# A change to a kernel

A Trainium2 kernel in raw Bass. Each change is traced through the code before it is run; then its result is given, and at the end why.

## The inputs

The reference program's inputs, by name, type and shape:

~~~text
x: float32 [4, 512, 512]
cond_2048: float32 [4, 512]
pos_BxS: int32 [4, 512]
mask_1x1xSxS_ff0: float32 [1, 1, 512, 512]
L0_cond_Wqkv: float32 [1536, 512]
L0_cond_q_bias: float32 [512]
L0_cond_v_bias: float32 [512]
L0_cond_scale_mul_log: float32 [1, 16, 1, 1]
L0_cond_Wproj: float32 [512, 512]
L0_cond_bproj: float32 [512]
L0_cond_Wada: float32 [3072, 512]
L0_cond_bada: float32 [3072]
L0_cond_Wfc1: float32 [2048, 512]
L0_cond_bfc1: float32 [2048]
L0_cond_Wfc2: float32 [512, 2048]
L0_cond_bfc2: float32 [512]
L1_cond_W_ada: float32 [1024, 512]
L1_cond_b_ada: float32 [1024]
L1_cond_Wq: float32 [512, 512]
L1_cond_Wkd: float32 [128, 512]
L1_cond_Wku: float32 [128, 128]
L1_cond_Wvu: float32 [128, 128]
L1_cond_Wo: float32 [512, 512]
L2_cond_ln1_w: float32 [512]
L2_cond_ln1_tw: float32 [512, 512]
L2_cond_ln2_w: float32 [512]
L2_cond_ln2_tw: float32 [512, 512]
L2_cond_Wq: float32 [512, 512]
L2_cond_Wk: float32 [64, 512]
L2_cond_Wv: float32 [64, 512]
L2_cond_Wo: float32 [512, 512]
L2_cond_Wg: float32 [2048, 512]
L2_cond_Wu: float32 [2048, 512]
L2_cond_Wd: float32 [512, 2048]
L3_cond_W1: float32 [8, 64, 256]
L3_cond_b1: float32 [8, 256]
L3_cond_W2: float32 [8, 256, 64]
L3_cond_b2: float32 [8, 64]
L3_cond_emb_W: float32 [512, 1024]
L3_cond_emb_b: float32 [1024]
L3_cond_ln_g: float32 [512]
L3_cond_ln_b: float32 [512]
L3_cond_out_W: float32 [512, 512]
L3_cond_out_b: float32 [512]
~~~

## The kernel

This version passes the check below. Parts that the changes do not touch are left out, as marked.

~~~python
from contextlib import ExitStack
import numpy as np
import concourse.bass as bass
from concourse import mybir
F32 = mybir.dt.float32
F32R = mybir.dt.float32r
I32 = mybir.dt.int32
ALU = mybir.AluOpType
ACT = mybir.ActivationFunctionType
AX = mybir.AxisListType
P = 128
B, T, C = 4, 512, 512
NT = T // P
# ... lines 14 to 18 left out
KB = 1024
# ... lines 20 to 26 left out
class Scope:
    def __init__(self, nc, ctx, tag):
        self.nc, self.ctx, self.tag, self.sems = nc, ctx, tag, []
    def sb(self, name, shape, dt=F32):
        return self.ctx.enter_context(self.nc.sbuf_tensor(f"{self.tag}_{name}", shape, dt))
    def room(self, R, name, shape, offset, dt=F32):
        return self.at(name, shape, dt, R.W0 + offset)
# ... lines 34 to 40 left out
    def runs(self):
        nums = sorted(s.num for s in self.sems)
        firsts = [n for n in nums if n - 1 not in nums]
        return [(n, next(m for m in range(n, nums[-1] + 2) if m not in nums)) for n in firsts]
# ... lines 45 to 70 left out
def modulation_products(pe, rows, g, w, ps):
    src = rows[:, 0 if g in MOD_COND else 1]
# ... lines 73 to 75 left out
def modulation_sums(pe, pick, rows, ps):
    for m in range(NK):
        mm = pe.matmul(ps[:, m * B:(m + 1) * B], rows[:, m * P:(m + 1) * P], pick[:], start=True, stop=True)
    return mm
def variances(v, x, mv, eps, rms):
    if rms:
        v.tensor_tensor(x, mv[:, :, 0], mv[:, :, 0], ALU.mult)
        v.drain()
        v.scalar_tensor_tensor(x, x, eps, mv[:, :, 1], ALU.add, ALU.add)
    else:
        v.tensor_scalar_add(x, mv[:, :, 1], eps)
    v.drain()
def inverse_deviations(v, R, i, first, last, eps, rms):
    part = slice(first, last)
    tiles = (R.rs4[:, 1, part], R.rs4[:, 0, part], R.rs4[:, 2, part], R.rs4[:, 3, part].bitcast(I32))
    if i == 0:
        v.drain()
        for n in range(first, last):
            v.bn_aggr(R.mv[:, n, :], R.st6[:, n, :])
        v.drain()
    if i == 1:
        variances(v, R.rs4[:, 0, part], R.mv[:, part], eps, rms)
        rsqrt_guess(v, *tiles)
    if i in (2, 3, 4):
        rsqrt_newton(v, *tiles)
# ... lines 101 to 115 left out
def condition(nc, R, D, weights):
    with ExitStack() as ctx:
        S = Scope(nc, ctx, "cond")
        NL0, NW = 4, 3
        groups = list(range(NL0)) + [NMOD, NMOD + 1]
        RING = 4
        wh, wl = weights
        w = S.sb("w", [P, RING, NK, C])
# ... lines 124 to 126 left out
        grow = S.room(R, "grow", [B, 4, C], 24 * KB)
        rows = S.sb("rows", [P, 2, C])
        pick = S.sb("pick", [P, B])
        c32 = S.sb("c32", [P, 1, NK, COLS])
        xn = S.room(R, "xn", [P, NT, C], 56 * KB)
# ... lines 132 to 136 left out
        red, cosr = (S.room(R, n, [P, B * NT, half], a * KB) for n, a in (("red", 18), ("cosr", 20)))
        cosF = S.room(R, "cosF", [P, B * NT, 2 * half], 64 * KB)
        sinS = S.room(R, "sinS", [P, B * NT, 2 * half], 68 * KB)
# ... lines 140 to 144 left out
        w_in = [S.sem(f"w_in{i}") for i in range(RING)]
# ... lines 146 to 152 left out
        with nc.Block() as block:
            @block.sync
            def _(sp):
                def modulation(i):
                    if i >= RING:
                        sp.wait_ge(mod_mm, i - RING + 1)
                    sp.dma_start(w[:, i % RING], D["wmod"][groups[i]]).then_inc(w_in[i % RING], 16)
# ... lines 160 to 192 left out
            def _(act):
                def rows_copy(g):
# ... lines 195 to 197 left out
                    act.activation(rows[:, g % 2, :], pm[g % 2][:], ACT.Copy).then_inc(mod_rows, 1)
                def split_hi(i):
                    act.wait_ge(chunk_in[i], 16)
                    act.activation(wh[:, i * GW:(i + 1) * GW], stage[:, i, :], ACT.Copy).then_inc(chunk_hi, 1)
# ... lines 202 to 227 left out
            def _(pe):
                def products(g):
                    pe.wait_ge(w_in[g % RING], 16 * (g // RING + 1))
                    if g >= 2:
                        pe.wait_ge(mod_rows, g - 1)
                    modulation_products(pe, c32, MOD_COND[0], w[:, g % RING], pm[g % 2]).then_inc(mod_mm, 1)
                def sums(g):
# ... lines 235 to 237 left out
                    if g < NL0:
                        mm = modulation_sums(pe, pick, rows[:, g % 2], ps[g % 2])
                    else:
                        mm = pe.matmul(ps[g % 2][0:B, :], pick[:], rows[:, g % 2, :], start=True, stop=True)
# ... lines 242 to 258 left out
            def _(v):
# ... lines 260 to 269 left out
                for i in range(5):
                    inverse_deviations(v, R, i, 0, NT, L0.eps, L0.rms)
# ... lines 272 to 306 left out
class Attn:
    def __init__(self, tag, D, NG, nk, eps, rms, scale, chunks_by_tile, masked, rope, gamma):
        self.tag, self.D, self.NG, self.nk, self.eps, self.rms = tag, D, NG, nk, eps, rms
# ... lines 310 to 317 left out
        self.U = NG * NT
        self.NO = 4 * D // P
        self.base = [sum(self.nkeys[q % NT] for q in range(u)) for u in range(self.U + 1)]
NG_KEYS, HALFB = 6, 64
FAR = NG_KEYS + HALFB
WIN = FAR + P
L0 = Attn("l0a", 32, 4, 4, 1e-6, False, 1.0, (4, 4, 4, 4), True, False, True)
L1 = Attn("l1a", 32, 4, 1, 1e-5, False, float(np.float32(1.0) / np.sqrt(np.float32(32.0))), (1, 2, 3, 4), True,
          True, False)
L2 = Attn("l2a", 64, 2, 1, 1e-6, True, 1.0, (4, 4, 4, 4), False, True, False)
class Next:
    def __init__(self, eps, rms, scale_g, shift_g, weights, tiles, nm):
        self.eps, self.rms, self.scale_g, self.shift_g = eps, rms, scale_g, shift_g
        self.weights, self.tiles, self.nm = weights, tiles, nm
def mlp_weights(R, tag, nm):
    shape = [P, 2, nm, NK * BLK]
    return (R.room(R, tag + "_stage", shape, 0), R.room(R, tag + "_wh", shape, 8 * nm * KB, F32R),
            R.room(R, tag + "_wl", shape, 16 * nm * KB, F32R))
def beyond(b):
    return isinstance(b, int) and b == B
def attention(nc, R, D, L, scale_g, shift_g, nxt, fetched=()):
    U, NG, QW, KW, SW, NO = L.U, L.NG, L.QW, L.KW, L.SW, L.NO
    QKW = QW + KW
    QKV = QW + KW + L.VW
    HD = L.D
    NTILE = 4 * U
    LAG = 6
    AHEAD = 2 if L is L0 else 1
    NP = 8
# ... lines 347 to 353 stand in the diff
    NS = 2 if is2 else 3
    VS = 2
    VALL = P if is1 else HD
    NSH = 2 if is0 else 1
    with ExitStack() as ctx:
        S = Scope(nc, ctx, L.tag)
        if is0:
            WCOLS = QKV_AT + NK * C
            o_wo = QKV_AT
        elif is1:
            o_kd, o_kv, o_wo = NK * C, NK * C + NK * P, NK * C + NK * P + 256
            WCOLS = o_wo + NK * C
        else:
            o_wo = NK * 640
            WCOLS = o_wo + NK * C
        wh_at = 0 if is0 else 16 * KB if is1 else 26 * KB
        wl_at = 32 * KB if is0 else wh_at + 4 * WCOLS if is1 else 50 * KB
        if is0:
            wh, wl = fetched
        else:
# ... lines 374 to 380 stand in the diff
        if not is0:
            rawv = S.sb("rawv", [P, NT, VALL])
        SL = 2 if is0 else 4
        stack = S.sb("stack", [P, NT, SL, NSH, SW], F32R)
        if not is0:
            kst = S.sb("kst", [P, NT, L.nks, SW], F32R)
        qT = S.sb("qT", [SW, 4, T], F32R)
        kT = S.sb("kT", [SW, 4 if is0 else 2 * L.nks, P + 3 * WIN if is1 else T], F32R)
# ... lines 389 to 395 stand in the diff
        rows_by = S.sb("rows_by", [P, 2, NT])
        mod = S.sb("mod", [P, 2, NK])
        nmin = S.sb("nmin", [P, NP])
        ssum = S.sb("ssum", [P, NP])
        rinv = S.sb("rinv", [P, NP])
        if is2:
            stage, = fetched
        elif is1:
            stage = prob[:, 0:8].rearrange("p s t -> p (s t)").rearrange("p (r w) -> p r w", w=WCH)
        NM = nxt.nm
        if NM:
            pre_stage, pre_wh, pre_wl = nxt.tiles
            pre_hi = S.sem("pre_hi")
        else:
            pre_stage, = nxt.tiles
        pre_in = S.sem("pre_in")
        if L.masked:
            mask = S.sb("mask", [P, NT, L.width[-1]])
        beat = S.sb("beat", [P, NP])
        if is0:
            qb = S.sb("qb", [P, C])
            G = S.sb("G", [P, C])
            bG = S.sb("bG", [P, C])
            nrm = S.sb("nrm", [P, 4, 4 * 8])
            sq = xn[:].rearrange("p r c -> p (r c)").rearrange("p (t w) -> p t w", w=QKW)
        if L.rope:
            NTAB = NT if is1 else B * NT
            cosF = S.sb("cosF", [P, NTAB, HD])
            sinS = S.sb("sinS", [P, NTAB, HD]) if is1 else S.room(R, "sinS", [P, NTAB, HD], 68 * KB)
            rot = S.sb("rot", [P, NT, QKW]) if is1 else S.room(R, "rot", [P, NT, QKW], 44 * KB)
        if is1:
# ... lines 427 to 431 left out
            VF = S.sb("VF", [P, VS, 3, L.VW])
            wmod = S.room(R, "wmod", [P, 2, NK, C], 0)
            shift = S.sb("shift", [P, NK, B])
            wmod_in = [S.sem(f"wmod_in{i}") for i in range(2)]
            rows = S.room(R, "rows", [P, C], tail_at + 16 * KB)
# ... lines 437 to 442 left out
        psT = [S.ps(f"psT{i}", [P, 512]) for i in range(2)]
# ... lines 444 to 449 left out
        xn_done, lnT_done, hf_done, hT_done = (S.sem(n) for n in ("xn_done", "lnT_done", "hf_done", "hT_done"))
        proj_done, raw_done, st_done, kst_done = (S.sem(n) for n in ("proj_done", "raw_done", "st_done", "kst_done"))
        qT_mm, kT_mm, qT_done, kT_done = (S.sem(n) for n in ("qT_mm", "kT_mm", "qT_done", "kT_done"))
        s_done, min_done, exp_done, rinv_done, p_done = (
            S.sem(n) for n in ("s_done", "min_done", "exp_done", "rinv_done", "p_done"))
        pT_mm, pT_done, pv_done, oh_done, ol_done = (
            S.sem(n) for n in ("pT_mm", "pT_done", "pv_done", "oh_done", "ol_done"))
        out_mm, out_done, g_in, xg_done = (S.sem(n) for n in ("out_mm", "out_done", "g_in", "xg_done"))
        ck_mm, ckh_done, ckl_done, v_mm, v_done = (
            S.sem(n) for n in ("ck_mm", "ckh_done", "ckl_done", "v_mm", "v_done"))
        chunks = split_chunks(WCOLS)
        WQ = C if is1 else 640
        EARLY = -(-o_wo // WCH)
        STACK_AT = (10, 11, 13, 14) if is0 else (10, 12, 13, 14)
        PROJ_AT = {n: (hg, t) for hg, at in ((2, (0, 2, 4, 11)), (3, (23, 24, 26, 27)), (4, (42, 43, 48, 49)),
                                             (5, (50, 51, 52, 57))) for t, n in enumerate(at)}
        V_AT = {n: (hg, t) for hg, at in ((1, (5, 6, 7, 8)), (2, (32, 33, 34, 35)), (3, (37, 38, 39, 40)),
                                          (4, (53, 54, 55, 56))) for t, n in enumerate(at)}
        MOD_AT = (20, 22, 36, 38)
        OUT_AT = (((9, 10), (17, 18), (19, 20), (21, 22)) if not is2 else
                  ((12, 12), (13, 13), (14, 14), (15, 15)))
        LAST_OUT = OUT_AT[-1][1]
        NRAW = NT if is0 else NT + 3 if is1 else NT + 2
        NSMALL = 1 if is0 else 4 if is1 else 2
        PRE = 0 if is1 else NT
        FETCHED = 2 if is2 else 0
# ... lines 476 to 484 stand in the diff
            return n - (NG - 2) * GS - NORM0
# ... lines 486 to 491 stand in the diff
            return w[:, off + k * n:off + (k + 1) * n]
        def jobs(n, first, more):
            hg, s = divmod(n, GS)
            todo = []
            if hg < NG:
                if is0 and n in PROJ_AT and (more or PROJ_AT[n][0] < NG):
                    todo.append(("proj", *PROJ_AT[n]))
                if is0 and n in V_AT and (more or V_AT[n][0] < NG):
                    todo.append(("v", *V_AT[n]))
                if not is0 and more and hg == NG - 1:
                    if 0 <= s - PROJ0 < NT:
                        todo.append(("proj", NG, s - PROJ0))
                    if 0 <= s - PROJ0 - NT < 2:
                        todo.append(("kv", NG, s - PROJ0 - NT))
                    if is1 and s - PROJ0 - NT == 2:
                        todo.append(("far", NG, 0))
            if is1 and first and n in MOD_AT:
                todo.append(("mod", 0, MOD_AT.index(n)))
            if is1 and first and n - 2 in MOD_AT:
                todo.append(("sum", 0, MOD_AT.index(n - 2)))
            if norm_step(n, more) in NORM_T:
                todo.append(("norm", 0, NORM_T.index(norm_step(n, more))))
            if more and is1 and hg == NG - 2 and s == NORM0 + NT + 2:
                todo.append(("ck", 0, 0))
            for x, at in enumerate(half for tile in OUT_AT for half in tile):
                if not first and n == at or n - NTILE == at:
# ... lines 518 to 535 left out
        def with_banks(todo, last=1, held=None):
            out = []
            for job in todo:
                if second(job):
                    last, held = held, None
                else:
                    last = 1 - (last if held is None else held)
                    held = last if job[0] in ("v", "out") else held
                out.append((job, last))
            return out, last, held
        def banked(first, more, last):
            bank, held, out = 1, None, []
            for n in range(NTILE + (LAST_OUT + 2 if last else 0)):
# ... lines 549 to 551 left out
        def steps(first, more):
            before = [] if first else [((kind, hg - NG, x), i) for (kind, hg, x), i in banked(first, True, False)[-1]]
            for n, todo in enumerate(banked(first, more, not more)):
                m = n - LAG
                yield n, todo, before, None if (first and m < 0) or m > NTILE + CL else m
                before = todo
        with nc.Block() as block:
            @block.sync
            def _(sp):
# ... lines 561 to 602 left out
                else:
                    if is2:
# ... lines 605 to 607 left out
            def _(pe):
                freed = {0: [], 1: []}
                def norm_transposes(bn, t, ps):
                    pe.wait_ge(xn_done, NT * bn - PRE + (t + 1))
                    for k in range(NK):
                        mm = pe.transpose(ps[:, k * P:(k + 1) * P], xn[:, t % XS, k * P:(k + 1) * P], R.ident[:])
# ... lines 614 to 674 left out
                def run(job, i, b, bn, bo):
# ... lines 676 to 688 left out
                    elif kind == "sum":
                        pe.wait_ge(mod_rows, x + 1)
                        modulation_sums(pe, pick, rows, psA[i]).then_inc(mod_sum, 1)
# ... lines 692 to 721 left out
                def scores(b, n, first):
# ... lines 723 to 731 left out
                    if n >= since(n) or not first:
                        pe.wait_ge(min_done, b * NTILE + (n - since(n) + 1))
# ... lines 734 to 744 left out
                def pT_copied(b, m):
                    return pT_done, NTILE * b + (m + 1)
                def transposes(b, m, first):
                    if not (first and m < 2):
                        pe.wait_ge(*pT_copied(b, m - 2))
                    pe.wait_ge(p_done, b * NTILE + (m + 1))
                    qt = m // 4 % NT
                    for c in range(L.parts[qt]):
                        k0 = (FAR if qt and c == 0 else 0) if is1 else c * P
                        mm = pe.transpose(psT[m % 2][:, c * P:(c + 1) * P], prob[:, m % NP, k0:k0 + P], R.ident[:])
                    mm.then_inc(pT_mm, 1)
                def weigh(b, u, first):
                    hg, qt = divmod(u % U, NT)
                    pe.wait_ge(*pT_copied(b, 4 * u + 3))
                    if qt == 0:
                        pe.wait_ge(v_done, (b * NG + (u // NT + 1)) * (2 if is0 else 1))
                    if qt == 0 and not (first and u == 0):
                        pe.wait_ge(oh_done, b * NG * NO + u // NT * NO)
                        pe.wait_ge(ol_done, b * NG * NO + u // NT * NO)
                    nk = L.parts[qt]
                    for c in range(nk):
                        for j in range(4):
                            o, row = divmod(j * HD, P)
                            v0 = j * HD if L.nk == 4 else 0
                            if is1 and c == 1:
                                v, rows = VF[0:FAR, hg % VS, qt - 1, :], FAR
# ... lines 771 to 777 stand in the diff
                    q_k = [(qT_done, 4 * NG * b + 4), (kT_done, L.nks * (NG * b + 1))]
                    freed[0], freed[1] = q_k, q_k
                    for n, todo, _, m in steps(first, more):
                        if m is not None and m % 4 == CL and not (first and m == CL):
                            weigh(b, m // 4 - 1, first)
                        if n + AHEAD < NTILE:
                            scores(b, n + AHEAD, first)
                        elif more and n < NTILE:
                            scores(b + 1, n + AHEAD - NTILE, False)
                        if m is not None and m < NTILE:
                            transposes(b, m, first)
                        for job, i in todo:
                            run(job, i, b, b + 1, b - 1 if n < NTILE else b)
                for n, (job, i) in enumerate(with_banks(START)[0]):
                    if n == NT - PRE and not is0:
                        pe.wait_ge(w_lo, 1 if is1 else EARLY)
                    if is1 and n == 2 * NT:
                        pe.wait_ge(w_lo, EARLY)
                    run(job, i, 0, 0, 0)
                for n in range(AHEAD):
                    scores(0, n, True)
                batch(0, True, True)
                with pe.Fori(1, B - 1) as b:
                    batch(b, False, True)
                batch(B - 1, False, False)
            @block.scalar
            def _(act):
                def norm_evacuate(bn, t, ps):
                    act.wait_ge(lnT_done, NT * bn - PRE + (t + 1))
                    for k in range(NK):
                        bias = R.zero[:] if (nxt.rms if beyond(bn) else L.rms) else mod[:, 1, k:k + 1]
                        op = act.activation(xn[:, t % XS, k * P:(k + 1) * P], ps[:, k * P:(k + 1) * P], ACT.Identity,
                                            bias=bias, scale=mod[:, 0, k:k + 1])
                    op.then_inc(hf_done, 1)
                def raw_copy(b, hg, t, ps, start):
# ... lines 813 to 820 left out
                    if is0:
                        act.activation(raw[:, t, hg % 2, :], ps[:, 0:QKW], ACT.Copy).then_inc(raw_done, 1)
                    else:
                        act.activation(raw[:, t, :, 0:QW], ps[:].rearrange("p (g w) -> p g w", w=QW), ACT.Copy,
                                       scale=0.125 if is2 else 1.0).then_inc(raw_done, 1)
                def kv_copy(b, hg, i, ps, start):
# ... lines 827 to 832 left out
                    if is1:
                        for n in range(2):
                            act.activation(raw[:, 2 * i + n, :, QW:QKW],
                                           src[:, n, 0:VALL].rearrange("p (g d) -> p g d", d=HD), ACT.Copy)
                    else:
                        for n in range(NG):
                            act.activation(raw[:, tt, n, QW:QKW], src[:, :, 0:VALL], ACT.Copy)
                    act.activation(rawv[:, tt, :], src[:, :, VALL:2 * VALL], ACT.Copy).then_inc(raw_done, 1)
                def far_copy(far, ps):
                    act.activation(far[:, :, 0:NG_KEYS], ps[:, None, 0:NG_KEYS * HALFB:HALFB].to_broadcast(
                        [P, 3, NG_KEYS]), ACT.Copy)
                    act.activation(far[:, :, NG_KEYS:FAR],
                                   ps[:, HALFB:HALFB + 3 * P].rearrange("p (q c) -> p q c", c=P)[:, :, 0:HALFB],
                                   ACT.Copy)
                def k_copy(slot, ps):
                    act.activation(kT[:, slot, 0:P], ps[0:SW, 0:P], ACT.Copy)
                    for q in range(3):
                        w0 = P + q * WIN
                        act.activation(kT[:, slot, w0:w0 + NG_KEYS], ps[0:SW, 0:NG_KEYS * HALFB:HALFB], ACT.Copy)
                        op = act.activation(kT[:, slot, w0 + NG_KEYS:w0 + WIN],
                                            ps[0:SW, q * P + HALFB:q * P + HALFB + HALFB + P], ACT.Copy)
                    return op
                def v_copy(b, hg):
# ... lines 856 to 858 left out
                    if is1:
                        act.activation(VF[0:FAR, hg % VS], farv[0:FAR, :, c0:c0 + HD], ACT.Copy)
                    act.activation(V[:, hg % VS], rawv[:, :, c0:c0 + HD], ACT.Copy).then_inc(v_done, 1)
                def run(job, i, b, bn, start=False):
# ... lines 863 to 866 left out
                    elif kind == "mod":
# ... lines 868 to 870 left out
                        act.activation(rows[:], psA[i][:], ACT.Copy).then_inc(mod_rows, 1)
                    elif kind == "ck":
                        act.wait_ge(ck_mm, bn + 1)
                        far_copy(farh, psA[i])
                        act.activation(ckh[:], psA[i][:], ACT.Copy).then_inc(ckh_done, 1)
                    elif kind == "proj":
                        raw_copy(b, hg, x, psA[i], start)
                    elif kind == "v" and second(job):
                        act.wait_ge(v_mm, 2 * g + (x // 2 + 1))
                        act.activation(V[:, hg % VS, x - 1:x + 1, :],
                                       psA[i][:, 0:2 * P].rearrange("p (t c) -> p t c", t=2),
                                       ACT.Copy).then_inc(v_done, 1)
                    elif kind == "kv":
                        kv_copy(b, hg, x, psA[i], start)
                    elif kind == "far":
                        act.wait_ge(proj_done, NRAW * (b + (1 if hg == NG else 0)) + NRAW)
                        act.activation(farv[0:FAR], psA[i][0:FAR, 0:3 * P].rearrange("p (q c) -> p q c", c=P),
                                       ACT.Copy).then_inc(raw_done, 1)
                    elif kind == "k":
                        slot = x if is0 else hg % 2 * L.nks + x
                        act.wait_ge(kT_mm, L.nks * g + (x + 1))
                        if is1:
                            k_copy(slot, psA[i]).then_inc(kT_done, 1)
                        else:
                            act.activation(kT[:, slot, :], psA[i][0:SW, :], ACT.Copy).then_inc(kT_done, 1)
                    elif kind == "q":
                        act.wait_ge(qT_mm, 4 * g + (x + 1))
                        act.activation(qT[:, x, :], psA[i][0:SW, :], ACT.Copy).then_inc(qT_done, 1)
                def exps(b, n):
                    w = L.width[n // 4 % NT]
                    act.wait_ge(min_done, b * NTILE + (n + 1))
                    src = prob[:, n % NP, :]
                    act.activation(prob[:, n % NP, 0:w], src[:, 0:w], ACT.Exp, bias=nmin[:, n % NP:n % NP + 1],
                                   scale=-1.0,
                                   accum_out=ssum[:, n % NP:n % NP + 1]).then_inc(exp_done, 1)
                def pT_copy(b, m, first):
                    u, j = divmod(m, 4)
                    w = P * L.parts[u % NT]
# ... lines 909 to 917 stand in the diff
                        k = hg % NG * NO + o
                        bias = R.vb[:, k:k + 1] if is0 else R.zero[:]
                        act.activation(oTh[:, k, :], psO[o][:], ACT.Identity, bias=bias).then_inc(oh_done, 1)
                def batch(b, first, more):
                    for n, _, todo, m in steps(first, more):
                        copy = m is not None and m - CL < NTILE and not (first and m < CL)
                        if copy and (m - CL) % 4 > 0:
                            pT_copy(b, m - CL, first)
                        if n < NTILE:
                            exps(b, n)
                        if copy and (m - CL) % 4 == 0:
                            pT_copy(b, m - CL, first)
                        if is0 and first and 0 <= n - PIECE_AT < NPIECES:
                            o, w, i, at = PIECES[n - PIECE_AT]
                            act.wait_ge(w_in[i], 16)
                            if o == QKV_AT:
                                act.wait_ge(R.rows_out, 16)
                            act.activation(wh[:, o:o + w], late[i][:, at:at + w], ACT.Copy).then_inc(w_hi, 1)
                        if is0 and first and n == GS + LAG + 1:
                            act.wait_ge(w_lo, NPIECES)
                        if n % GS == LAG + 1 and n <= NTILE + LAG + 1 and not (first and n == LAG + 1):
                            o_copy(b, n // GS - 1)
                        for job, i in todo:
                            run(job, i, b, b + 1)
                        if not is0 and n % GS == VCP and (n // GS < NG - 1 or more and n // GS == NG - 1):
                            v_copy(b, n // GS + 1)
                def split_hi(some):
                    for i in some:
# ... lines 946 to 948 left out
                        act.activation(wh[:, o:o + n], stage[:, i % 2, 0:n], ACT.Copy).then_inc(w_hi, 1)
                if not is0:
                    split_hi(range(EARLY) if is2 else [0])
                for n, (job, i) in enumerate(with_banks(START)[0]):
                    if n == 2 and EARLY > 1 and is1:
                        split_hi([1])
                    if n == NT and not is0:
                        split_hi(range(min(EARLY, 2), len(chunks)))
                    run(job, i, 0, 0, True)
                if not is0:
                    v_copy(0, 0)
                batch(0, True, True)
                with act.Fori(1, B - 1) as b:
                    batch(b, False, True)
                batch(B - 1, False, False)
                if NM:
                    act.wait_ge(pre_in, 16)
                    if is2:
                        act.wait_ge(proj_done, NRAW * B)
                        act.wait_ge(st_done, 4 * NG * B)
                    for m in range(NM):
                        act.activation(pre_wh[:, 0, m, :], pre_stage[:, 0, m, :], ACT.Copy).then_inc(pre_hi, 1)
            @block.vector
            def _(v):
                def rows_of(b):
                    return 0 if beyond(b) else b * NT
                def tile_stats(n):
                    v.bn_stats(R.st6[:, n, :], R.X[:, n, :])
                def statistics(i, first, last, eps, rms):
# ... lines 978 to 985 stand in the diff
                    at = 0 if beyond(b) else b
                    v.tensor_copy(rows_by[:, 0, :], R.rs4[:, 1, bass.ds(at * NT, NT)])
                    if not rms:
                        v.tensor_copy(rows_by[:, 1, :], R.mv[:, bass.ds(at * NT, NT), 0])
                    v.tensor_copy(mod[:, 0, :], R.M[:, gain, :, bass.ds(at, 1)].rearrange("p k o -> p (k o)"))
                    if not rms:
                        v.tensor_copy(mod[:, 1, :], R.M[:, bias, :, bass.ds(at, 1)].rearrange("p k o -> p (k o)"))
                    v.drain()
                def rows_of(b):
                    return 0 if beyond(b) else b * NT
                def norm_rows(b, t):
                    if nxt.rms if beyond(b) else L.rms:
                        v.tensor_scalar_mul(xn[:, t % XS, :], R.X[:, rows_of(b) + t, :],
                                            rows_by[:, 0, t:t + 1]).then_inc(xn_done, 1)
                    else:
                        v.tensor_scalar(xn[:, t % XS, :], R.X[:, rows_of(b) + t, :], rows_by[:, 1, t:t + 1],
                                        rows_by[:, 0, t:t + 1], ALU.subtract, ALU.mult).then_inc(xn_done, 1)
                def norm_split(b, t, start=False):
                    tok = slice(t * P, (t + 1) * P)
                    hf = xn[:, t % XS, :].rearrange("p (k q) -> p k q", q=P)
                    if is0 and t == 0 and not start:
                        v.wait_ge(v_mm, 2 * NG * b)
                    v.wait_ge(hf_done, NT * b - PRE + (t + 1))
                    v.tensor_copy(hTh[:, :, tok], hf)
                    v.drain()
                    v.tensor_tensor(hTl[:, :, tok], hf, f32(hTh[:, :, tok]), ALU.subtract).then_inc(hT_done, 1)
# ... lines 1012 to 1069 left out
                def stack_head(b, hg, j, start=False):
# ... lines 1071 to 1073 left out
                    if is0:
                        src = of_group(hg).rearrange("p t (s j d) -> p t s j d", s=2, d=HD)[:, :, :, j, :]
                        part = stack[:, :, j % SL].rearrange("p t s (a d) -> p t (s a) d", d=HD)
                        v.tensor_copy(part[:, :, 0:4:3, :], src)
                        v.tensor_copy(part[:, :, 2:5:2, :], src)
                        v.drain()
                        v.tensor_tensor(part[:, :, 1:6:4, :], src, f32(part[:, :, 0:4:3, :]),
                                        ALU.subtract).then_inc(st_done, 1)
                    else:
                        src = of_group(hg)[:, :, j * HD:(j + 1) * HD]
                        part = stack[:, :, j % SL, 0, :]
                        v.tensor_copy(part[:, :, 0:HD], src)
                        if is1:
                            v.tensor_copy(part[:, :, 2 * HD:3 * HD], src)
                        v.drain()
                        v.tensor_tensor(part[:, :, HD:2 * HD], src, f32(part[:, :, 0:HD]),
                                        ALU.subtract).then_inc(st_done, 1)
                def stack_k(b, hg, start=False):
# ... lines 1092 to 1096 left out
                    for i, part in hi:
                        v.tensor_copy(kst[:, :, i, part * HD:(part + 1) * HD], src)
                    v.drain()
                    for i, part in lo:
                        op = v.tensor_tensor(kst[:, :, i, part * HD:(part + 1) * HD], src,
# ... lines 1102 to 1125 left out
                def minima(b, n, first):
                    qt = n // 4 % NT
                    w = L.width[qt]
                    v.wait_ge(s_done, b * NTILE + (n + 1))
                    if not (first and n < NP):
                        v.wait_ge(pT_mm, b * NTILE + (n - NP + 1))
# ... lines 1132 to 1136 left out
                def inverse_sums(b, u):
                    v.wait_ge(exp_done, b * NTILE + (4 * u + 4))
                    s0 = 4 * u % NP
                    v.reciprocal(rinv[:, s0:s0 + 4], ssum[:, s0:s0 + 4]).then_inc(rinv_done, 1)
                def o_rest(b, hg):
                    for o in range(NO):
                        k = hg % NG * NO + o
                        v.wait_ge(oh_done, b * NG * NO + (hg * NO + o + 1))
                        bias = R.vb[:, k:k + 1] if is0 else R.zero[:]
                        v.scalar_tensor_tensor(oTl[:, k, :], psO[o][:], bias, f32(oTh[:, k, :]), ALU.add,
                                               ALU.subtract).then_inc(ol_done, 1)
                def residual(bo, t, ps):
                    v.wait_ge(out_mm, NT * bo + (t + 1))
                    x = R.X[:, bo * NT + t, :]
                    if is0:
                        if t == 0:
                            v.wait_ge(xg_done, bo + 1)
                        v.tensor_tensor(xn[:, t % XS, :], ps[:], G[:], ALU.mult)
                        v.drain()
                        v.tensor_tensor(x, x, xn[:, t % XS, :], ALU.add).then_inc(out_done, 1)
                    else:
                        v.tensor_tensor(x, ps[:], x, ALU.add).then_inc(out_done, 1)
                def prepare(b, s, hg):
                    if is0:
                        p = s - (2 if hg == NG else 0)
                        if p == 1:
                            qk_bias(b, hg)
                        if p == 2:
# ... lines 1165 to 1178 stand in the diff
                            rope_half(b, hg, s - 1)
                        if s in (3, 4):
                            rope_cosines(b, hg, 2 * (s - 3), 2)
                        if s in (5, 6):
                            rope_add(hg, 2 * (s - 5), 2)
                        if s == 7:
                            stack_k(b, hg)
                    elif is2:
                        if s == 6:
                            rope_half(b, hg, 0)
                            rope_half(b, hg, 1)
                        if s == 7:
                            rope_cosines(b, hg)
                        if s == 9:
                            rope_add(hg)
                        if s == 10:
                            stack_k(b, hg)
                    else:
                        first_half, second_half, cos, add = (6, 7, 8, 9) if hg == NG else (1, 3, 5, 7)
                        if s == first_half:
                            rope_half(b, hg, 0)
                        if s == second_half:
                            rope_half(b, hg, 1)
                        if s == cos:
                            rope_cosines(b, hg)
                        if s == add:
                            rope_add(hg)
                        if s == 10:
                            stack_k(b, hg)
                    if s in (STACK_AT):
                        stack_head(b, hg, STACK_AT.index(s))
                def batch(b, first, more):
                    for n, _, todo, m in steps(first, more):
                        hg, s = divmod(n, GS)
                        if n < NTILE:
                            minima(b, n, first)
                        if n % 4 == 0 and n <= NTILE and not (first and n == 0):
                            inverse_sums(b, n // 4 - 1)
                        if hg < NG and (more or hg < NG - 1):
                            prepare(b, s, hg + 1)
                        if is0 and first and 0 <= n - PIECE_AT - 1 < NPIECES:
                            o, w, i, at = PIECES[n - PIECE_AT - 1]
                            v.wait_ge(w_hi, n - PIECE_AT)
                            v.tensor_tensor(wl[:, o:o + w], late[i][:, at:at + w], f32(wh[:, o:o + w]),
                                            ALU.subtract).then_inc(w_lo, 1)
                        if is0 and first and n == FIRST_AT:
                            v.wait_ge(R.x_in, 16 * (B - 1))
                        if first:
                            statistics(n - FIRST_AT, FIRST_TILE, B * NT, L.eps, L.rms)
# ... lines 1228 to 1234 stand in the diff
                        if x + 1 in NORM_T:
                            norm_rows(bn, NORM_T.index(x + 1))
                        if s == LAG + 2 and n <= NTILE + LAG + 2 and not (first and n == LAG + 2):
                            o_rest(b, hg - 1)
                        if NM and n == NTILE + LAG + 2:
                            for m in range(NM):
                                v.wait_ge(pre_hi, m + 1)
                                v.tensor_tensor(pre_wl[:, 0, m, :], pre_stage[:, 0, m, :], f32(pre_wh[:, 0, m, :]),
                                                ALU.subtract)
                        for job, i in todo:
                            run(job, i, b, b + 1, b - 1 if n <= NTILE else b)
                    v.drain()
                if is0:
                    v.wait_ge(small_in, 16 * NSMALL)
                if is1:
                    v.wait_ge(small_in, 16 * NSMALL)
                    for t in range(NT):
                        tile_stats(t)
                    for i in range(5):
                        inverse_deviations(v, R, i, 0, NT, L.eps, L.rms)
                    norm_factors(0)
                    norm_rows(0, 0)
                    norm_rows(0, 1)
                def split_lo(some):
                    for i in some:
                        o, n = chunks[i]
# ... lines 1261 to 1263 left out
                if is2:
# ... lines 1265 to 1306 left out
            def _(pool):
                if is1:
                    padded_rows(pool, R, c32, c32_zero, c32_done)
                def batch(b):
                    for u in range(U):
                        pool.wait_ge(rinv_done, b * U + (u + 1))
# ... lines 1313 to 1321 left out
                        if is0 and u >= U - 4:
                            if u == U - 4:
                                pool.wait_ge(g_in, 32 * (b + 1))
                            x = R.X[:, b * NT + (u - (U - 4)), :]
                            add = pool.tensor_tensor(x, x, bG[:], ALU.add)
                            if u == U - 1:
# ... lines 1328 to 1356 left out
def mlp(nc, R, D, tag, swiglu, eps, scale_g, shift_g, weights):
# ... lines 1358 to 1361 left out
    with ExitStack() as ctx:
        S = Scope(nc, ctx, tag)
# ... lines 1364 to 1370 left out
        xn = S.sb("xn", [P, NT, C]) if swiglu else S.room(R, "xn", [P, NT, C], 48 * KB)
        st6, mv, rs4 = R.st6, R.mv, R.rs4
        if not swiglu:
            b1c = S.sb("b1c", [P, 2 * MT])
            G = S.sb("G", [P, B, C])
            share = S.room(R, "share", [P, NT, C], 56 * KB)
            b1 = S.sb("b1", [P, HID // P])
            wmod = S.room(R, "wmod", [P, NK, C], 64 * KB)
            bG = wmod
            rows = S.sb("rows", [P, C])
# ... lines 1381 to 1398 left out
        with nc.Block() as block:
# ... lines 1400 to 1421 left out
            def _(pe):
# ... lines 1423 to 1480 left out
                def sums(n):
# ... lines 1482 to 1484 left out
                    modulation_sums(pe, pick, rows, psM[1]).then_inc(mod_sum, 1)
# ... lines 1486 to 1496 left out
            def _(act):
                def split_hi(par, m, count):
                    if not (isinstance(count, int) and count == 0):
                        act.wait_ge(w_in[par], count)
                    act.activation(wh[:, par, m, :], stage[:, par, m, :], ACT.Copy).then_inc(w_hi, 1)
# ... lines 1502 to 1513 left out
                def body(i, more, first=False):
                    if not swiglu:
                        act.drain()
                        act.activation(b1c[:], b1[:, bass.ds(i * (2 * MT), 2 * MT)], ACT.Copy)
# ... lines 1518 to 1546 left out
                def rows_copy(n):
                    act.wait_ge(mod_mm, n + 1)
                    act.activation(rows[:], psM[0][:], ACT.Copy).then_inc(mod_rows, 1)
# ... lines 1550 to 1558 left out
            def _(v):
# ... lines 1560 to 1564 left out
                def norm_scales():
# ... lines 1566 to 1569 left out
                    variances(v, rs4[:, 0, late], mv[:, late], eps, swiglu)
# ... lines 1571 to 1677 left out
def experts(nc, R, D):
# ... lines 1679 to 1685 left out
    with ExitStack() as ctx:
        S = Scope(nc, ctx, "l3")
        wh = S.room(R, "wh", [P, WCOLS], 24 * KB, F32R)
        wl = S.room(R, "wl", [P, WCOLS], 48 * KB, F32R)
        xs = S.sb("xs", [P, NT, E, 2, LAT], F32R)
        stage = S.room(R, "stage", [P, 2, WCH], 0)
        xT1 = S.room(R, "xT1", [P, E, T], 0, F32R)
# ... lines 1693 to 1719 left out
        def shared(first, last):
            seq = [] if first else [("z", k) for k in range(NK)]
            for e in range(HALF, E):
                seq += [] if first else [("o", e - HALF)]
                seq += [] if last else [("x", i) for i in X_AT.get(e, ())]
# ... lines 1725 to 1727 left out
        with nc.Block() as block:
# ... lines 1729 to 1743 left out
            def _(pe):
# ... lines 1745 to 1801 left out
                def batch(b, first, last, par):
                    banks = shared(first, last)
                    ring[:] = [(xT_done, b * E + (E - 1)), (xT_done, b * E + E)]
                    for e in range(E):
                        if e + 1 < E:
                            up(b, e + 1, par)
                        elif not last:
# ... lines 1809 to 1812 left out
                        if e >= HALF:
                            if not first:
                                out_projection(b - 1, e - HALF, banks["o", e - HALF])
                            if not last:
                                if e == min(X_AT):
                                    pe.wait_ge(xs_done, NT * (b + 2))
                                for i in X_AT.get(e, ()):
# ... lines 1820 to 1837 left out
            def _(act):
                for i, (o, n) in enumerate(chunks):
                    act.wait_ge(w_in[i % 2], 16 * (i // 2 + 1))
                    act.activation(wh[:, o:o + n], stage[:, i % 2, 0:n], ACT.Copy).then_inc(w_hi, 1)
                def x_copy(b, e, i, par):
                    act.wait_ge(xT_mm, b * E + (e + 1))
                    act.activation(xT[par][:, e, :], psX[i][:], ACT.Copy).then_inc(xT_done, 1)
# ... lines 1845 to 1859 left out
                def y_copy(b):
                    for t in range(NT):
                        act.wait_ge(yf_mm, NT * b + (t + 1))
                        act.activation(y[:, t, :], psY[t][:], ACT.Copy).then_inc(yc_done, 1)
                def batch(b, first, last, par):
                    banks = shared(first, last)
                    for e in range(E):
                        if e + 1 < E:
                            hidden(b, e + 1, first)
                        elif not last:
# ... lines 1870 to 1877 left out
                        if not last:
                            for i in X_AT.get(e, ()):
# ... lines 1880 to 1893 left out
            def _(v):
# ... lines 1895 to 1941 left out
                def batch(b, first, last):
                    banks = shared(first, last)
                    for e in range(E):
                        if e + 1 < E:
                            hidden_hi(b, e + 1, first)
                        elif not last:
# ... lines 1948 to 1957 left out
                        if 1 <= e <= NT and not last:
# ... lines 1959 to 1992 left out
def build(nc, D):
    with ExitStack() as ctx:
        R = Scope(nc, ctx, "res")
        R.X = R.sb("X", [P, B * NT, C])
        R.ident = R.sb("ident", [P, P])
        R.identr = R.sb("identr", [P, P], F32R)
        R.M = R.sb("M", [P, NMOD, NK, B])
        R.cT = R.sb("cT", [P, NK, B])
        R.sc = R.sb("sc", [P, NK, B])
        R.mb = R.sb("mb", [P, NMOD, NK])
        R.gb = R.sb("gb", [P, 2, NK])
        R.smB = R.sb("smB", [P, 16])
        R.vb = R.sb("vb", [P, NK])
        R.zero = R.sb("zero", [P, 1])
        R.hTh = R.sb("hTh", [P, NK, T], F32R)
        R.hTl = R.sb("hTl", [P, NK, T], F32R)
        R.st6 = R.sb("st6", [P, B * NT, 6])
        R.mv = R.sb("mv", [P, B * NT, 2])
        R.rs4 = R.sb("rs4", [P, 4, B * NT])
        R.sb("W", [P, ROOM // 4])
        R.W0 = nc.sbuf_base - ROOM
        R.x_in, R.tab_out, R.rows_out = (R.sem(n) for n in ("x_in", "tab_out", "rows_out"))
        cols = QKV_AT + NK * C
        w0a = (R.room(R, "l0a_wh", [P, cols], 0, F32R), R.room(R, "l0a_wl", [P, cols], 32 * KB, F32R))
        condition(nc, R, D, w0a)
        w0, w2 = mlp_weights(R, "l0m", 2), mlp_weights(R, "l2m", 3)
        stage2 = (R.room(R, "l2a_stage", [P, 2, WCH], 0),)
        attention(nc, R, D, L0, L0_SCALE1, L0_SHIFT1, Next(1e-6, False, L0_SCALE2, L0_SHIFT2, "l0m_w", w0, 2), w0a)
        mlp(nc, R, D, "l0m", False, 1e-6, L0_SCALE2, L0_SHIFT2, w0)
        attention(nc, R, D, L1, L1_SCALE, L1_SHIFT, Next(1e-6, True, L2_SCALE1, None, "l2a_w", stage2, 0))
# ... lines 2023 to 2032 left out
def layout(i):
# ... lines 2034 to 2084 left out
    for q in range(NT):
        rows, near = slice(q * P, (q + 1) * P), q * P - HALFB
        if q == 0:
            seen[rows, 0:P] = ~hidden[rows, 0:P]
        else:
            far = np.arange(NG_KEYS) * HALFB
            seen[rows, 0:NG_KEYS] = ~hidden[rows][:, far] & (far < near)
            seen[rows, NG_KEYS:WIN] = ~hidden[rows, near:near + HALFB + P]
# ... lines 2093 to 2110 left out
~~~

## The check

Each version is built for the chip and then run in the instruction-level simulator with its race detector on. The run must end, and the outputs must be finite and agree with the reference within bounds. A version can fail by a data race, a semaphore race, a deadlock, NaN or inf, wrong values, a read of memory that it has not written, or a refusal by the build. The simulator fills memory that was never written with NaN and refuses most reads of bytes that still belong to an earlier tile.

## Change 1, to the kernel above

~~~diff
--- before.py
+++ after.py
@@ -347,7 +347,7 @@
     CL = 1
     PROJ0 = 0
     NORM0 = 7 if L is L0 else LAG + 1
-    NORM_T = (0, 1, 3, 4) if L is L0 else (0, 1, 2, 3)
+    NORM_T = (0, 1, 2, 3) if L is L1 else (0, 1, 3, 4)
     VCP = max(LAG + 2, PROJ0 + NT + 3)
     GS = 4 * NT
     is0, is1, is2 = L is L0, L is L1, L is L2
@@ -374,7 +374,8 @@
             wh = S.room(R, "wh", [P, WCOLS], wh_at, F32R)
             wl = S.room(R, "wl", [P, WCOLS], wl_at, F32R)
         hTh, hTl = R.hTh, R.hTl
-        XS = 2 if is0 else NT
+        XS = NT if is1 else 2
+        RING = 4 if is0 else 8 if is1 else 6
         xn = S.sb("xn", [P, XS, C])
         NR = 2 if is0 else NG
         raw = S.room(R, "raw", [P, NT, NR, QKW], 16 * KB) if is2 else S.sb("raw", [P, NT, NR, QKW])
@@ -389,7 +390,8 @@
         V = S.sb("V", [P, VS, NT, L.VW])
         prob = S.sb("prob", [P, NP, T])
         tail_at = wl_at + 4 * WCOLS
-        PT = S.sb("PT", [P, 4, T]) if is2 else S.room(R, "PT", [P, 4, T], tail_at)
+        PT_shape = [P, RING, 2 * P if is1 else T]
+        PT = S.sb("PT", PT_shape) if is2 else S.room(R, "PT", PT_shape, tail_at)
         oTh = S.room(R, "oTh", [P, NK, T], tail_at + 8 * KB, F32R) if is1 else S.sb("oTh", [P, NK, T], F32R)
         oTl = S.sb("oTl", [P, NK, T], F32R)
         late = [S.at(f"late{i}", [P, NK * T], F32, nc.sbuf_base - (16 - 8 * i) * KB) for i in range(2)]
@@ -476,9 +478,10 @@
         PIECES = [(3 * GW + o, GW // 2, 0, o) for o in (0, GW // 2)] + [(QKV_AT + o, C, 1, o) for o in range(0, NK * C, C)]
         PIECE_AT, NPIECES = 4, len(PIECES) if is0 else len(chunks)
         FIRST_TILE = (B - 1) * NT if is2 else NT
-        FIRST_AT = NT * NT + 1 if is2 else 2
+        FIRST_AT = NT * NT + 2 if is2 else 2
         LAST_TILE = (B - 1) * NT
-        LAST_AT = 9 if is2 else 14
+        LAST_AT = 6 if is2 else 14
+        SMALL_AT = {0: (0,), 1: (1,), 4: (2,), 5: (3, 4)}
         def norm_step(n, more):
             if is2 and not more:
                 return n - GS - 11
@@ -486,6 +489,12 @@
         def s_bank(n):
             n = n % NTILE
             return NS - 2 if n == NTILE - 1 and NTILE % NS else n % NS
+        def slot(m):
+            m = m % NTILE
+            return m % RING + (2 if m >= NTILE - NTILE % RING else 0)
+        def held_until(m):
+            last = next(k for k in range(m - 1, m - NTILE, -1) if slot(k) == slot(m))
+            return last // 4 + 1
         def since(n):
             return next(d for d in range(1, NTILE) if s_bank(n - d) == s_bank(n))
         def w3(w, off, n, k):
@@ -771,7 +780,7 @@
                             else:
                                 v, rows = V[:, hg % VS, qt if is1 else c, v0:v0 + HD], P
                             mm = pe.matmul(psO[o][row:row + HD, qt * P:(qt + 1) * P],
-                                           v, PT[0:rows, j, c * P:(c + 1) * P],
+                                           v, PT[0:rows, slot(4 * u + j), c * P:(c + 1) * P],
                                            start=(c == 0), stop=(c == nk - 1))
                     mm.then_inc(pv_done, 1)
                 def batch(b, first, more):
@@ -909,9 +918,9 @@
                     if is0 and first and m == 0:
                         act.wait_ge(R.tab_out, 32)
                     act.wait_ge(pT_mm, b * NTILE + (m + 1))
-                    if not (first and u == 0):
-                        act.wait_ge(pv_done, b * U + u)
-                    act.activation(PT[:, j, 0:w], psT[m % 2][:, 0:w], ACT.Copy).then_inc(pT_done, 1)
+                    if not (first and held_until(m) <= 0):
+                        act.wait_ge(pv_done, b * U + held_until(m))
+                    act.activation(PT[:, slot(m), 0:w], psT[m % 2][:, 0:w], ACT.Copy).then_inc(pT_done, 1)
                 def o_copy(b, hg):
                     act.wait_ge(pv_done, b * U + (hg + 1) * NT)
                     for o in range(NO):
@@ -978,8 +987,8 @@
                     if 0 <= i < last - first:
                         v.drain()
                         tile_stats(first + i)
-                    else:
-                        inverse_deviations(v, R, i - (last - first), first, last, eps, rms)
+                    for part in SMALL_AT.get(i - (last - first), ()):
+                        inverse_deviations(v, R, part, first, last, eps, rms)
                 def norm_factors(b):
                     rms, gain, bias = ((nxt.rms, nxt.scale_g, nxt.shift_g) if beyond(b) else
                                        (L.rms, scale_g, shift_g))
@@ -1165,14 +1174,13 @@
                             qk_squares(hg)
                         if p == 3:
                             qk_norms()
-                        if p == 4:
+                        if s == 6:
                             rsqrt_guess(v, *qk_tiles)
                             rsqrt_newton(v, *qk_tiles)
-                        if p == 5:
+                        if s == 7:
                             rsqrt_newton(v, *qk_tiles)
-                        if p == 6:
                             qk_factors(hg)
-                        if p == 7:
+                        if s == 9:
                             qk_scale(hg)
                     elif is2 and hg < NG:
                         if s in (1, 2):
@@ -1228,7 +1236,7 @@
                         if not more:
                             statistics(n - LAST_AT, 0, LAST_TILE, nxt.eps, nxt.rms)
                         bn, x = b + 1 if more else B, norm_step(n, more)
-                        if x == -2:
+                        if x == -1:
                             norm_factors(bn)
                         if x - 2 in NORM_T:
                             norm_split(bn, NORM_T.index(x - 2))
~~~

### Trace

**Step 1. Hunks.**
- `NORM_T`: L2 moves from (0,1,2,3) to (0,1,3,4); L0 and L1 keep theirs.
- `XS`: L2's `xn` goes from 4 to 2 slots. `RING` is 4/8/6 for L0/L1/L2.
- `PT`: shapes [P,4,512], [P,8,256], [P,6,512].
- `FIRST_AT` 17→18 and `LAST_AT` 9→6 for L2; `SMALL_AT` is new.
- `slot`, `held_until` are new; `weigh` and `pT_copy` index and wait through them (`pv_done`).
- `statistics` runs its small parts by `SMALL_AT`.
- L0's q/k norm steps move to s = 6, 7, 9.
- `norm_factors` moves from x == -2 to x == -1.

**Step 2. Space and shape of PT.** L1: 8·256·4 = 8192 bytes, the same as 4·512·4, so it ends where `oTh` begins, at `tail_at + 8 * KB`. L2: 6·2048 = 12288, up 4096, while `xn` falls from 8192 to 4096; net zero. Does L1 ever need more than 256 columns? `weigh` for is1 takes `V[..., qt]` at c = 0 and `VF` at c = 1, and `transposes` knows only k0 = FAR or 0. The formula for `L.parts` is left out, but these readers only make sense for at most two parts.

**Step 3. Slots, L0 and L1.** L0: NTILE = 64, 64 % 4 = 0, slot = m % 4, `held_until(m)` = (m-4)//4+1 = u: the old wait exactly. L1: slot = m % 8, last = m-8, result u-1. The reader of tile m-8 is `weigh(u-2)`, whose increment brings `pv_done` to b·U+u-1. Correct. The first batch skips u = 0 and 1, which are first uses.

**Step 4. Slots, L2.** U = 8, NTILE = 32, 32 % 6 = 2. Tiles 24..29 take 0..5, tile 30 takes 2, tile 31 takes 3. Unit 7 holds 4,5,2,3: distinct. For tile 30, k = 26, so the wait is b·U+7, which is `weigh(6)`. Next batch: m = 0 finds k = -8, result -1 (unit -2, correct); m = 1 finds -7, result -1; m = 2 finds -2, result 0; m = 3 finds -1, result 0; m = 4, 5 find -4, -3, result 0; m = 6 finds 0, result 1. The tail tiles run as negative m in the following batch: m = -2 gives slot 2, k = -6, result -1, right. In the first batch m = 0..5 skip the wait, and those six slots are fresh. Reader and writer share `slot`, and `m % NTILE` agrees for negative units too.

**Step 5. Can that wait deadlock?** Tightest is reuse distance 4 at tile 30. PE issues `weigh(6)` at m = 29 before `transposes(29)`, needing only the copy of tile 27. ACT copies tile 30 at m = 31. No cycle. Tile 6 waits for `weigh(0)`, issued at m = 5. No cycle.

**Step 6. Does the weaker wait expose something else on ACT?** The old `pv_done` wait also ordered V overwrites. `v_copy(b, hg+1)` runs at s = VCP = 8 and overwrites group hg-1's slot. Its own wait is left out, but at s = 7 `o_copy` already issued `act.wait_ge(pv_done, b * U + (hg + 1) * NT)` for group hg-1. That covers V and VF. psT reuse is governed by `pT_copied(m-2)`, unchanged.

**Step 7. L2's xn with two slots.** For the middle batches x = n-7. `norm_rows` at n = 6, 7, 9, 10; PE norm jobs at 7, 8, 10, 11; ACT one step later; `norm_split` at 9, 10, 12, 13. At n = 9 the code runs split t = 0, then rows t = 2 into slot 0. Split has waited `hf_done`, which follows `lnT_done`, so the PE and ACT accesses are over. Its own read precedes the write on the same engine, and `norm_split` ends in `v.drain()`, which stands between the two. n = 10 is the same for slot 1. In the final batch x = n-27: rows 26, 27, 29, 30, splits 29, 30, 32, 33, the same interleave.

The hT writes end at n = 13, and projections of the next batch start at n = 16 behind semaphores. The PE, ACT and vector loops all take job banks from the same `banked` function. Could three jobs in a step stall PE? The evacuation at ACT step n+1 needs `scores(n+1)` and `transposes` of step n, both issued before the jobs. No cycle follows. The remaining job list is left out.

**Step 8. norm_factors at x == -1.** Rows for t = 0 also fall at x = -1. The factors block stands first and ends in `v.drain()`, so `rows_by` is settled. ACT reads `mod` only behind `lnT_done`, after `xn_done`. Earlier ACT reads of `mod` were awaited by the preceding batch's `hf_done` waits.

**Step 9. statistics.** During tile steps the key is negative, so nothing else fires; all five parts occur once in order. L0 and L1 first: 12 tiles from n = 2, parts at 14, 15, 18, 19; factors at 38. Last: tiles 14..25, parts to 31; factors at 38. L2 first: tiles 12..15 at 18..21, parts at 22, 23, 26, 27, before NTILE = 32 and before batch 2 needs them. L2 last: tiles 0..11 at 6..17, parts 18, 19, 22, 23; factors at 26.

Are tiles 8..11 final when measured? `OUT_AT` is 12, 13, 14, 15 and the vector loop uses the delayed list, so residuals run at the ends of 13, 14, 15, 16. `tile_stats(8)` is at 14, tile 9 at 15, 10 at 16, 11 at 17, each after `v.drain()`. The margin is now zero steps but the order holds. Two Newton parts together match the back-to-back `range(5)` calls.

**Step 10. L0 q/k norms.** `rsqrt_newton` is now directly followed by `qk_factors`. Is there a drain? The body is left out, but the L1 start runs part 4 and then `norm_factors(0)`, whose first copy reads `R.rs4[:, 1]` with no drain between. The Vector page says such a read is stale without separation, so a passing Newton likely drains at its end. For hg < NG, norms at 3, guess at 6; for hg == NG, norms at s = 5, guess at 6. Scale at 9 precedes the first `stack_head` at 10. The raw half being scaled is not refilled meanwhile: `PROJ_AT` group 3 starts at n = 23 and fills slot 1, while n = 16..30 prepares slot 0; group 5 starts at 50, after slot 1 is stacked at 46. `sq` is consumed by step 5 at latest, and `norm_rows` already overwrote `xn` at s = 6 before the old scale step.

**Step 11. Names.** `slot` is assigned locally only in ACT's `run` and is a parameter of `k_copy`; `weigh` and `pT_copy` see the function. Negative offsets beside a loop variable give non-negative targets, since b is at least 1.

**Step 12. Weighing.** No fault was found. The riskiest access is L2's tile 30 copy into PT slot 2 at distance 4, closed by `act.wait_ge(pv_done, b * U + held_until(m))` with 7; next is `tile_stats(8)` one step after its residual, closed by engine order and `v.drain()`. The remaining risk lies in the left-out job list and helpers. The forecast is a pass.

Verdict before the run: it passes the check (chance of passing: 86 in 100).

### Result

The version passed the check.

## Why change 1 passed

A near version deadlocked:

~~~text
DeadlockException: Deadlock detected!
simulate(): machine quiescent with 10 timeline(s) still parked — deadlock:
  Core 0: PE waits for ACT, ACT waits for PE.
  The program has branches, so an instruction said to be still to come may never run.
  Core 0: PE is stuck at I-18912 (RegisterAlu, just before kernel.py:762): l2a_pT_done (Sem121) is 26 and must be >= 27. ACT I-20694 (Activation, kernel.py:922) adds 1 on each pass of its loop, and ACT is stuck in that loop at I-20713; 70 more instructions would add to it.
[cut]
~~~

From that version to this one:

~~~diff
--- before.py
+++ after.py
@@ -491,7 +491,8 @@
             return NS - 2 if n == NTILE - 1 and NTILE % NS else n % NS
         def slot(m):
+            m = m % NTILE
             return m % RING + (2 if m >= NTILE - NTILE % RING else 0)
         def held_until(m):
-            last = next(k for k in range(m - 1, m - NTILE, -1) if slot(k % NTILE) == slot(m))
+            last = next(k for k in range(m - 1, m - NTILE, -1) if slot(k) == slot(m))
             return last // 4 + 1
         def since(n):
@@ -780,5 +781,5 @@
                                 v, rows = V[:, hg % VS, qt if is1 else c, v0:v0 + HD], P
                             mm = pe.matmul(psO[o][row:row + HD, qt * P:(qt + 1) * P],
-                                           v, PT[0:rows, slot(u % U * 4 + j), c * P:(c + 1) * P],
+                                           v, PT[0:rows, slot(4 * u + j), c * P:(c + 1) * P],
                                            start=(c == 0), stop=(c == nk - 1))
                     mm.then_inc(pv_done, 1)
~~~

The ring of L2 is the fragile place: `RING` is 6 and `NTILE` is 32, so the last two tiles are shifted by 2. Tiles 25 to 31 of a batch are copied in the next `batch` call as negative m. In `slot`, the line `m = m % NTILE` keeps them right. Tile 26 comes as m = -6 and gets slot 2. Its last holder is k = -12, so `held_until` gives -2, and in batch 1 ACT waits for `pv_done` 6, which `weigh` of unit 5 supplies.

The near version lacked that line. It took slot(-6) = 0 but searched with `slot(k % NTILE)`, which found k = -8, tile 24. The result -1 makes the wait 7, the increment of `weigh` for unit 6. That unit reads tiles 24 to 27 and first needs all their copies, tile 26 included.

The message fits. `l2a_pT_done` stands at 26, so tiles 0 to 25 are copied. PE needs 27, which is the `pT_copied(b, m - 2)` wait of `transposes` for tile 28 (b = 1, m = -4), and it issues `weigh` of unit 6 only at tile 29. That ACT's stuck wait is this one on `pv_done` is likely; the message does not name it.

The rule comes from the code: a slot's wait may name only a unit whose copies all precede the waiting copy.

On a chip. No chip run of this version is shown, and a pass in the simulator leaves that open.

The trace in hindsight. The forecast was right. Step 4 decided it: it tried negative m ("m = -2 gives slot 2, k = -6, result -1, right") and noted that `m % NTILE` agrees for negative units. Step 5 ruled out the cycle by issue order. Recounted: m = 0 gives k = -8, m = 2 gives k = -2, m = 6 gives k = 0; norm, residual and statistics steps agree too. Step 7 left the job list open, and step 10 inferred a drain inside `rsqrt_newton` from its use elsewhere; step 2 inferred at most two parts for L1. The pass settles these for the simulator.

To carry over. When a ring's length does not divide the batch and tail tiles run as negative indices in the next loop pass, evaluate slot and last-holder functions at those negative indices, and check that no copy waits for the unit that consumes it.
